# A change to a kernel

A Trainium2 kernel in Tile. Each change is traced through the code before it is run; then its result is given, and at the end why.

## The inputs

From the reference program:

~~~python
kernel_name = 'mk_decoder_postln_d1_seqx_r2_0d2d95'
~~~

The reference program's inputs, by name, type and shape:

~~~text
x: float32 [8, 512, 512]
ctx_1024: float32 [8, 512, 512]
mask_BxS2_bf1: bool [8, 512]
L0_attn_ln_w: float32 [512]
L0_attn_ln_b: float32 [512]
L0_attn_in_proj_w: float32 [512, 2048]
L0_attn_conv_w: float32 [1024, 4]
L0_attn_conv_b: float32 [1024]
L0_attn_x_proj_w: float32 [1024, 64]
L0_attn_dt_proj_w: float32 [32, 1024]
L0_attn_dt_proj_b: float32 [1024]
L0_attn_A_log: float32 [1024, 16]
L0_attn_D_param: float32 [1024]
L0_attn_out_proj_w: float32 [1024, 512]
L0_attn_res_scale: float32 [1]
L0_xattn_Wq: float32 [512, 512]
L0_xattn_bq: float32 [512]
L0_xattn_Wk: float32 [512, 512]
L0_xattn_bk: float32 [512]
L0_xattn_Wv: float32 [512, 512]
L0_xattn_bv: float32 [512]
L0_xattn_Wo: float32 [512, 512]
L0_xattn_bo: float32 [512]
L0_ffn_wg: float32 [32, 512]
L0_ffn_w1: float32 [32, 512, 512]
L0_ffn_w2: float32 [32, 512, 512]
L0_ffn_w3: float32 [32, 512, 512]
L0_ffn_sw1: float32 [512, 512]
L0_ffn_sw2: float32 [512, 512]
L0_ffn_sw3: float32 [512, 512]
~~~

## The kernel

This version passes the check below.

~~~python
from contextlib import ExitStack
import concourse.bass as bass
import concourse.tile as tile
from concourse import mybir
from concourse.masks import make_identity
F32 = mybir.dt.float32
I32 = mybir.dt.int32
U8 = mybir.dt.uint8
AF = mybir.ActivationFunctionType
ALU = mybir.AluOpType
AX = mybir.AxisListType
PSUM = bass.MemoryType.PSUM
DRAM = bass.MemoryType.DRAM
P = 128
B, S, D = 8, 512, 512
DC = D // P
EPS = 1e-5
LN_EXP = "natural_log_exp_and_others"
DI = 1024
NST = 16
RANK = 32
CC = DI // P
T = 256
NT_ = T // P
NG = 4
NPB = 3
NH = 16
HD = 32
SC = S // P
E = 32
K = 4
G = 8
EG = E // G
LG = 4
N = B * S
CAP = int(1.25 * N * K / E)
SLOTS = E * CAP
CJ = CAP // P
HALF = CAP // 2
ROW = D + E + 1
def rsqrt(nc, pool, var, n, name):
    v = pool.tile([P, n], F32, tag=f"{name}v")
    nc.vector.tensor_scalar(v, var, EPS, None, ALU.add)
    r = pool.tile([P, n], F32, tag=f"{name}r")
    nc.scalar.activation(r, v, AF.Ln)
    nc.scalar.activation(r, r, AF.Exp, scale=-0.5)
    m = pool.tile([P, n], F32, tag=f"{name}m")
    nc.vector.tensor_tensor(m, v, r, ALU.mult)
    nc.vector.tensor_tensor(m, m, r, ALU.mult)
    nc.vector.tensor_scalar(m, m, -0.5, 1.5, ALU.mult, ALU.add)
    o = pool.tile([P, n], F32, tag=f"{name}o")
    nc.vector.tensor_tensor(o, r, m, ALU.mult)
    return o
def layernorm(nc, pool, tiles, outs, name):
    n = len(tiles)
    mv = pool.tile([P, n, 2], F32, tag=f"{name}mv")
    for j, t in enumerate(tiles):
        st = pool.tile([P, 6], F32, tag=f"{name}st")
        nc.vector.bn_stats(st, t)
        nc.vector.bn_aggr(mv[:, j, :], st)
    r = rsqrt(nc, pool, mv[:, :, 1], n, name)
    for j, (t, o) in enumerate(zip(tiles, outs)):
        nc.vector.tensor_scalar(o, t, mv[:, j, 0:1], r[:, j : j + 1], ALU.subtract, ALU.mult)
def layers(ctx, tc, a, x1d, filld, based, xbuf):
    nc = tc.nc
    cp = ctx.enter_context(tc.tile_pool(name="l_const", bufs=1))
    sm = ctx.enter_context(tc.tile_pool(name="l_small", bufs=2))
    gm = ctx.enter_context(tc.tile_pool(name="l_gate", bufs=1))
    p1 = ctx.enter_context(tc.tile_pool(name="l_p1", bufs=1))
    p2 = ctx.enter_context(tc.tile_pool(name="l_p2", bufs=2))
    p3 = ctx.enter_context(tc.tile_pool(name="l_p3", bufs=3))
    bcp = ctx.enter_context(tc.tile_pool(name="l_bc", bufs=4))
    dp = ctx.enter_context(tc.tile_pool(name="l_dram", bufs=2, space=DRAM))
    psm = ctx.enter_context(tc.tile_pool(name="l_psm", bufs=2, space=PSUM))
    psy = ctx.enter_context(tc.tile_pool(name="l_psy", bufs=1, space=PSUM))
    pss = ctx.enter_context(tc.tile_pool(name="l_pss", bufs=2, space=PSUM))
    pso = ctx.enter_context(tc.tile_pool(name="l_pso", bufs=1, space=PSUM))
    ident = cp.tile([P, P], F32, name="l_ident")
    make_identity(nc, ident)
    def const(name, shape, src):
        t = cp.tile(shape, F32, name=f"l_{name}")
        nc.sync.dma_start(t, src)
        return t
    def rows(w):
        return w.rearrange("(c p) f -> p c f", p=P)
    lnw = const("lnw", [P, DC], a["ln_w"])
    lnb = const("lnb", [P, DC], a["ln_b"])
    cw = const("cw", [P, CC, 4], rows(a["conv_w"]))
    cb = const("cb", [P, CC], a["conv_b"])
    w_x = const("w_x", [P, CC, RANK + 2 * NST], rows(a["x_proj_w"]))
    w_dt = const("w_dt", [RANK, DI], a["dt_proj_w"])
    b_dt = const("b_dt", [P, CC], a["dt_proj_b"])
    dpar = const("dpar", [P, CC], a["D_param"])
    rs = const("rs", [P, 1], a["res_scale"].partition_broadcast(P))
    aneg = const("aneg", [P, CC, NST], rows(a["A_log"]))
    nc.scalar.activation(aneg, aneg, AF.Exp)
    nc.vector.tensor_scalar(aneg, aneg, -1.0, None, ALU.mult)
    conv_tail = cp.tile([P, CC, 3], F32, name="l_conv_tail")
    state = cp.tile([P, CC, NST], F32, name="l_state")
    das = [cp.tile([P, NG, T + 1], F32, name=f"l_da{i}") for i in range(2)]
    for da in das:
        nc.gpsimd.memset(da[:, :, 0:1], 0.0)
    bq = const("bq", [P, DC], a["bq"])
    nc.vector.tensor_scalar(bq, bq, HD**-0.5, None, ALU.mult)
    bk = const("bk", [P, DC], a["bk"])
    bv = const("bv", [P, DC], a["bv"].rearrange("(c p) -> p c", p=P))
    bo = const("bo", [P, D], a["bo"].partition_broadcast(P))
    wg = const("wg", [P, DC, E], rows(a["wg"]))
    ones = cp.tile([P, P], F32, name="l_ones")
    nc.gpsimd.memset(ones, 1.0)
    before = cp.tile([P, P], F32, name="l_before")
    nc.gpsimd.affine_select(
        out=before, in_=ones, pattern=[[1, P]], compare_op=ALU.is_gt, fill=0.0, base=0, channel_multiplier=-1
    )
    lower = cp.tile([P, G, G], F32, name="l_lower")
    nc.gpsimd.affine_select(
        out=lower,
        in_=ones[:, 0 : G * G].rearrange("p (g j) -> p g j", g=G),
        pattern=[[1, G], [-1, G]],
        compare_op=ALU.is_gt,
        fill=0.0,
        base=0,
        channel_multiplier=0,
    )
    early = cp.tile([P, SC, E], F32, name="l_early")
    nc.gpsimd.iota(
        early, pattern=[[0, SC], [-1, E]], base=E, channel_multiplier=0, allow_small_or_imprecise_dtypes=True
    )
    first = cp.tile([P, SC, E], F32, name="l_first")
    nc.gpsimd.iota(
        first, pattern=[[0, SC], [CAP, E]], base=-SLOTS, channel_multiplier=0, allow_small_or_imprecise_dtypes=True
    )
    taken = cp.tile([P, SC + 1, E], F32, name="l_taken")
    nc.gpsimd.memset(taken, 0.0)
    qas, kas = [], []
    for i in range(NPB):
        qas.append(cp.tile([P, S], F32, name=f"l_qa{i}"))
        kas.append(cp.tile([P, S], F32, name=f"l_ka{i}"))
        for t in (qas[i], kas[i]):
            for r0 in (HD, 2 * HD + HD):
                nc.gpsimd.memset(t[r0 : r0 + HD], 1.0)
    va = cp.tile([P, SC, NH // 2, 3 * HD], F32, name="l_va")
    nc.gpsimd.memset(va[:, :, :, HD : 2 * HD], 1.0)
    mu8 = p3.tile([P, D], F32, tag="row", name="mu8").bitcast(U8)[0:B, 0:S]
    nc.sync.dma_start(mu8, a["mask"])
    fl = p3.tile([P, D], F32, tag="row", name="fl")
    nc.vector.tensor_copy(fl[0:B, :], mu8)
    nc.vector.tensor_scalar(fl[0:B, :], fl[0:B, :], -1.0, 1e8, ALU.add, ALU.mult)
    nc.sync.dma_start(filld, fl[0:B, :])
    def big(tag, name):
        return p1.tile([P, SC * ROW], F32, tag=tag, name=name)
    def quad(tag, name):
        return big(tag, name)[:, 0 : DC * S].rearrange("p (c t) -> p c t", c=DC)
    zero = big("s3", "zero")[:, 0:ROW]
    nc.gpsimd.memset(zero, 0.0)
    nc.gpsimd.iota(zero.bitcast(I32)[:, D + E :], pattern=[[0, 1]], base=N, channel_multiplier=1)
    nc.sync.dma_start(based[N : N + P, :], zero[:, 0:D])
    def clear(e):
        nc.sync.dma_start(
            xbuf[e * CAP : (e + 1) * CAP, :].rearrange("(j p) d -> p j d", p=P),
            zero.unsqueeze(1).to_broadcast([P, CJ, ROW]),
        )
    def pieces():
        w_in, w_out = rows(a["in_proj_w"]), rows(a["out_proj_w"])
        xs = [w_in[:, :, 2 * q * P : 2 * (q + 1) * P] for q in range(CC // 2)]
        zs = [w_in[:, :, DI + 2 * q * P : DI + 2 * (q + 1) * P] for q in range(CC // 2)]
        outs = [w_out[:, 2 * q : 2 * q + 2, :] for q in range(CC // 2)]
        n = B * (S // T)
        order = list(xs)
        for i in range(n):
            order += (outs if i else []) + zs + (xs if i + 1 < n else [])
        order += outs
        got = None
        for src in order + [None]:
            nxt = None
            if src is not None:
                nxt = p2.tile([P, 4 * 2 * P], F32, tag="wm", name="wm").rearrange(
                    "p (c f) -> p c f", c=src.shape[1]
                )
                nc.sync.dma_start(nxt, src)
            if got is not None:
                yield got
            got = nxt
    piece = pieces()
    def load_x(b, t, f):
        f["xt"] = xt = p1.tile([P, NT_, D], F32, tag="xt", name="xt")
        nc.sync.dma_start(xt, a["x"][b, t * T : (t + 1) * T, :].rearrange("(j p) d -> p j d", p=P))
    def norm_x(f):
        xt = f["xt"]
        f["xn"] = xn = p1.tile([P, NT_, D], F32, tag="o", name="xn")
        layernorm(nc, sm, [xt[:, j, :] for j in range(NT_)], [xn[:, j, :] for j in range(NT_)], "ln1")
    def flip_x(f):
        xn = f["xn"]
        f["xnT"] = xnT = p1.tile([P, DC, T], F32, tag="xnT", name="xnT")
        f["xs"] = {}
        for q in range(DC // 2):
            ps = psm.tile([P, 2, T], F32, tag="mm", name="ps_t")
            for i in range(2):
                dc = 2 * q + i
                for j in range(NT_):
                    nc.tensor.transpose(ps[:, i, j * P : (j + 1) * P], xn[:, j, dc * P : (dc + 1) * P], ident)
                nc.scalar.activation(
                    xnT[:, dc, :], ps[:, i, :], AF.Identity, bias=lnb[:, dc : dc + 1], scale=lnw[:, dc : dc + 1]
                )
    def project(f, name):
        w = next(piece)
        ps = psm.tile([P, 2, T], F32, tag="mm", name=name)
        for i in range(2):
            for dc in range(DC):
                nc.tensor.matmul(
                    ps[:, i, :],
                    w[:, dc, i * P : (i + 1) * P],
                    f["xnT"][:, dc, :],
                    start=(dc == 0),
                    stop=(dc == DC - 1),
                )
        return ps
    def convolve(t, q, f):
        c0 = 2 * q
        ps = project(f, "ps_x")
        xp = p1.tile([P, 2, T + 3], F32, tag="xp", name="xp")
        if t == 0:
            nc.gpsimd.memset(xp[:, :, 0:3], 0.0)
        else:
            nc.gpsimd.tensor_copy(xp[:, :, 0:3], conv_tail[:, c0 : c0 + 2, :])
        nc.scalar.copy(xp[:, :, 3:], ps)
        if t < S // T - 1:
            nc.gpsimd.tensor_copy(conv_tail[:, c0 : c0 + 2, :], xp[:, :, T : T + 3])
        f["xs"][q] = xs = p2.tile([P, 2, T], F32, tag="xs", name="xs", bufs=6)
        for i in range(2):
            c = c0 + i
            acc = xs[:, i, :]
            nc.scalar.activation(acc, xp[:, i, 0:T], AF.Identity, bias=cb[:, c : c + 1], scale=cw[:, c, 0:1])
            for k in range(1, 4):
                nc.vector.scalar_tensor_tensor(
                    acc, xp[:, i, k : k + T], cw[:, c, k : k + 1], acc, ALU.mult, ALU.add
                )
    def gate_x(q, f):
        if q == 0:
            f["zs"] = p1.tile([P, CC, T], F32, tag="zs", name="zs")
        nc.scalar.copy(f["zs"][:, 2 * q : 2 * q + 2, :], project(f, "ps_z"))
    def silu(*tiles):
        for v in tiles:
            tc.keep_in_program_order(nc.scalar.activation(v, v, AF.Silu))
        tc.keep_in_program_order(nc.scalar.preload_act_table_set(LN_EXP))
    def x_proj(f):
        psd = psm.tile([P, 2, T], F32, tag="mm", name="ps_d")
        for c in range(CC):
            nc.tensor.matmul(
                psd[0:64, 0, :], w_x[:, c, :], f["xs"][c // 2][:, c % 2, :], start=(c == 0), stop=(c == CC - 1)
            )
        f["xd"] = xd = p1.tile([64, T], F32, tag="xd", name="xd")
        nc.scalar.copy(xd, psd[0:64, 0, :])
        f["scr"] = scr = dp.tile([2 * NST, T], F32, tag="scr", name="scr")
        nc.sync.dma_start(scr, xd[RANK : RANK + 2 * NST, :])
    def bcast(f, g):
        got = []
        for r0 in (g * NG, NST + g * NG):
            got.append(bcp.tile([P, NG, T], F32, tag="bc", name="bc"))
            nc.sync.dma_start(got[-1], f["scr"][r0 : r0 + NG, :].partition_broadcast(P))
        return got
    def prepare(q, f):
        ps = psm.tile([P, 2, T], F32, tag="mm", name="ps_dt")
        u = p1.tile([P, 2, T], F32, tag="u", name="u")
        dt = p2.tile([P, 2, T], F32, tag="dt", name="dt")
        for i in range(2):
            c = 2 * q + i
            nc.tensor.matmul(
                ps[:, i, :], w_dt[:, c * P : (c + 1) * P], f["xd"][0:RANK, :], start=True, stop=True
            )
            nc.scalar.activation(u[:, i, :], ps[:, i, :], AF.Abs, bias=b_dt[:, c : c + 1])
            nc.scalar.activation(dt[:, i, :], ps[:, i, :], AF.Relu, bias=b_dt[:, c : c + 1])
        nc.scalar.activation(u, u, AF.Exp, scale=-1.0)
        l = p1.tile([P, 2, T], F32, tag="l", name="l")
        nc.scalar.activation(l, u, AF.Ln, bias=1.0)
        w = dtx = p2.tile([P, 2, T], F32, tag="dtx", name="dtx")
        nc.scalar.activation(w, u, AF.Identity, bias=1.0)
        nc.vector.scalar_tensor_tensor(w, w, -1.0, u, ALU.add, ALU.subtract)
        nc.vector.tensor_tensor(l, l, w, ALU.subtract)
        nc.vector.tensor_tensor(dt, dt, l, ALU.add)
        nc.vector.tensor_tensor(dtx, dt, f["xs"][q], ALU.mult)
        return dt, dtx
    def scan(t, c, g, ready, bc, da):
        i = c % 2
        dt, dtx = ready
        last = state[:, c, g * NG : (g + 1) * NG].unsqueeze(2)
        for n in range(NG):
            nc.scalar.activation(
                da[:, n, 1:], dt[:, i, :], AF.Exp, scale=aneg[:, c, g * NG + n : g * NG + n + 1]
            )
        h = p3.tile([P, NG, T + 1], F32, tag="h", name="h", bufs=4)
        if t == 0:
            nc.gpsimd.memset(h[:, :, 0:1], 0.0)
        else:
            nc.gpsimd.tensor_copy(h[:, :, 0:1], last)
        steps = h[:, :, 1:]
        nc.vector.tensor_tensor(steps, dtx[:, i, :].unsqueeze(1).to_broadcast([P, NG, T]), bc[0], ALU.mult)
        flat = h.rearrange("p n t -> p (n t)")
        nc.vector.tensor_tensor_scan(flat, da.rearrange("p n t -> p (n t)"), flat, 0.0, ALU.mult, ALU.add)
        if t < S // T - 1:
            nc.vector.tensor_copy(last, h[:, :, T : T + 1])
        return h
    def collect(c, g, h, bc, py):
        steps = h[:, :, 1:]
        nc.vector.tensor_tensor(steps, steps, bc[1], ALU.mult)
        for n in range(NG):
            s = (g * NG + n, c % 2)
            nc.tensor.matmul(py[:, c % 2, :], ident, h[:, n, 1:], start=(s == (0, 0)), stop=(s == (NST - 1, 1)))
    def gated(q, f, py):
        xs, zs = f["xs"].pop(q), f["zs"]
        for i in range(2):
            c = 2 * q + i
            nc.vector.scalar_tensor_tensor(
                xs[:, i, :], xs[:, i, :], dpar[:, c : c + 1], py[:, i, :], ALU.mult, ALU.add
            )
        pair = slice(2 * q, 2 * q + 2)
        nc.vector.tensor_tensor(zs[:, pair, :], zs[:, pair, :], xs, ALU.mult)
    def back(b, t, f):
        yg = f["zs"]
        o = p1.tile([P, NT_, D], F32, tag="o", name="o")
        outs = [o[:, j, :] for j in range(NT_)]
        pos = [psm.tile([P, D], F32, tag="mm", name="po") for j in range(NT_)]
        for q in range(CC // 2):
            w = next(piece)
            for j in range(NT_):
                for i in range(2):
                    c = 2 * q + i
                    nc.tensor.matmul(
                        pos[j], yg[:, c, j * P : (j + 1) * P], w[:, i, :], start=(c == 0), stop=(c == CC - 1)
                    )
        for j in range(NT_):
            x = p3.tile([P, D], F32, tag="row", name="xj")
            nc.sync.dma_start(x, a["x"][b, t * T + j * P : t * T + (j + 1) * P, :])
            nc.scalar.mul(x, x, 2.0)
            nc.vector.scalar_tensor_tensor(outs[j], pos[j], rs, x, ALU.mult, ALU.add)
        layernorm(nc, sm, outs, outs, "ln2")
        for j in range(NT_):
            r0 = b * S + t * T + j * P
            nc.sync.dma_start(x1d[r0 : r0 + P, :], outs[j])
    loaded = {}
    def load(name):
        loaded[name] = w = p2.tile([P, DC, D], F32, tag="wa", name="wa")
        nc.sync.dma_start(w, rows(a[name]))
    def new(shape, name):
        return gm.tile([P, SC, *shape], F32, tag=name, name=name)
    def wide(t, shape):
        return t.to_broadcast([P, SC, *shape])
    def pick(b, x2t, x2T):
        pl = psm.tile([P, SC, E], F32, tag="mm", name="ps_l")
        for j in range(SC):
            for dc in range(DC):
                nc.tensor.matmul(
                    pl[:, j, :], x2T[:, dc, j * P : (j + 1) * P], wg[:, dc, :], start=(dc == 0), stop=(dc == DC - 1)
                )
        m1 = new([1], "g_m1")
        nc.vector.tensor_reduce(m1, pl, AX.X, ALU.max)
        sc = new([E], "g_sc")
        nc.vector.tensor_tensor(sc, pl, wide(m1, [E]), ALU.subtract)
        nc.scalar.activation(sc, sc, AF.Exp)
        nc.vector.tensor_reduce(m1, sc, AX.X, ALU.add)
        nc.vector.reciprocal(m1, m1)
        nc.vector.tensor_tensor(sc, sc, wide(m1, [E]), ALU.mult)
        gs = new([G], "g_gs")
        nc.vector.tensor_reduce(gs.unsqueeze(3), sc.rearrange("p j (g e) -> p j g e", g=G), AX.X, ALU.max)
        rank = new([G], "g_rank")
        for j in range(SC):
            other = gs[:, j : j + 1, :].to_broadcast([P, G, G])
            own = gs[:, j, :].unsqueeze(2).to_broadcast([P, G, G])
            eq = gm.tile([P, G, G], F32, tag="g_eq", name="g_eq")
            nc.vector.tensor_tensor(eq, other, own, ALU.is_equal)
            nc.vector.tensor_tensor(eq, eq, lower, ALU.mult)
            gt = gm.tile([P, G, G], F32, tag="g_gt", name="g_gt")
            nc.vector.tensor_tensor(gt, other, own, ALU.is_gt)
            nc.vector.tensor_tensor(gt, gt, eq, ALU.add)
            nc.vector.tensor_reduce(rank[:, j, :].unsqueeze(2), gt, AX.X, ALU.add)
        nc.vector.tensor_scalar(rank, rank, float(LG), None, ALU.is_lt)
        kept = rank.unsqueeze(3).to_broadcast([P, SC, G, EG])
        work = new([E], "g_work")
        w4 = work.rearrange("p j (g e) -> p j g e", g=G)
        nc.vector.tensor_tensor(w4, sc.rearrange("p j (g e) -> p j g e", g=G), kept, ALU.mult)
        nc.vector.tensor_scalar(rank, rank, -1.0, None, ALU.add)
        nc.vector.tensor_tensor(w4, w4, kept, ALU.add)
        picked = []
        w = new([K], "g_w")
        for k in range(K):
            nc.vector.tensor_reduce(w[:, :, k : k + 1], work, AX.X, ALU.max)
            oh = gm.tile([P, SC, E], F32, tag=f"g_oh{k}", name="g_oh")
            nc.vector.tensor_tensor(
                oh, work, wide(w[:, :, k : k + 1], [E]), ALU.is_equal
            )
            nc.vector.tensor_tensor(oh, oh, early, ALU.mult)
            m2 = new([1], "g_m2")
            nc.vector.tensor_reduce(m2, oh, AX.X, ALU.max)
            nc.vector.tensor_tensor(oh, early, wide(m2, [E]), ALU.is_equal)
            if k < K - 1:
                nc.vector.scalar_tensor_tensor(work, oh, -4.0, work, ALU.mult, ALU.add)
            picked.append(oh)
        ws = new([1], "g_ws")
        nc.vector.tensor_reduce(ws, w, AX.X, ALU.add)
        nc.vector.tensor_scalar(ws, ws, 1e-9, None, ALU.add)
        nc.vector.reciprocal(ws, ws)
        any_ = new([E], "g_any")
        nc.vector.tensor_tensor(any_, picked[0], picked[1], ALU.add)
        nc.vector.tensor_tensor(any_, any_, picked[2], ALU.add)
        nc.vector.tensor_tensor(any_, any_, picked[3], ALU.add)
        nc.vector.tensor_tensor(sc, sc, any_, ALU.mult)
        nc.vector.tensor_tensor(x2t[:, :, D : D + E], sc, wide(ws, [E]), ALU.mult)
        nc.gpsimd.iota(
            x2t.bitcast(I32)[:, :, D + E :], pattern=[[P, SC], [0, 1]], base=b * S, channel_multiplier=1
        )
        return picked, any_
    def place(x2t, picked, any_):
        flat = any_.rearrange("p j e -> p (j e)")
        pb = psm.tile([P, SC * E], F32, tag="mm", name="ps_b")
        nc.tensor.matmul(pb, before, flat, start=True, stop=True)
        pn = psm.tile([P, SC * E], F32, tag="mm", name="ps_n")
        nc.tensor.matmul(pn, ones, flat, start=True, stop=True)
        for j in range(SC):
            nc.vector.tensor_tensor(taken[:, j + 1, :], taken[:, j, :], pn[:, j * E : (j + 1) * E], ALU.add)
        pos = new([E], "g_pos")
        nc.vector.tensor_tensor(
            pos, pb.rearrange("p (j e) -> p j e", j=SC), taken[:, 0:SC, :], ALU.add
        )
        nc.vector.tensor_copy(taken[:, 0, :], taken[:, SC, :])
        fits = new([E], "g_fits")
        nc.vector.tensor_scalar(fits, pos, float(CAP), None, ALU.is_lt)
        nc.vector.tensor_tensor(pos, pos, first, ALU.add)
        nc.vector.tensor_tensor(pos, pos, fits, ALU.mult)
        ds_ = new([K], "g_ds")
        for k in range(K):
            nc.vector.tensor_tensor(picked[k], picked[k], pos, ALU.mult)
            nc.vector.tensor_reduce(ds_[:, :, k : k + 1], picked[k], AX.X, ALU.add)
        dest = gm.tile([P, SC, K], I32, tag="g_dest", name="dest")
        nc.vector.tensor_scalar(dest, ds_, float(SLOTS), None, ALU.add)
        for j in range(SC):
            for k in range(K):
                nc.gpsimd.indirect_dma_start(
                    out=xbuf,
                    out_offset=bass.IndirectOffsetOnAxis(ap=dest[:, j, k : k + 1], axis=0),
                    in_=x2t[:, j, :],
                    in_offset=None,
                    bounds_check=SLOTS - 1,
                    oob_is_err=False,
                )
    def units(b):
        st = {}
        todo = []
        def unit(weight):
            return lambda fn: todo.append((weight, fn))
        @unit(0)
        def _():
            load("Wv")
            st["cT"] = cT = quad("s2", "cT")
            nc.sync.dma_start(cT, rows(a["ctx"][b]))
            st["mk"] = mk = p1.tile([P, S], U8, tag="mk", name="mk")
            nc.sync.dma_start(mk, a["mask"][b : b + 1, :].to_broadcast([P, S]))
            st["x1T"] = quad("s1", "x1T")
        def fetch(j):
            st["xr"] = xr = p3.tile([P, D], F32, tag="row", name="xr")
            nc.sync.dma_start(xr, x1d[b * S + j * P : b * S + (j + 1) * P, :])
        def flip(j):
            if j == 0:
                fetch(0)
            xr = st["xr"]
            if j + 1 < SC:
                fetch(j + 1)
            ps = psm.tile([P, DC, P], F32, tag="mm", name="ps_tr")
            for dc in range(DC):
                nc.tensor.transpose(ps[:, dc, :], xr[:, dc * P : (dc + 1) * P], ident)
            nc.scalar.copy(st["x1T"][:, :, j * P : (j + 1) * P], ps)
        def dense(lhs, rhs):
            ps = psm.tile([P, S], F32, tag="mm", name="ps_p")
            for dc in range(DC):
                nc.tensor.matmul(ps, lhs(dc), rhs(dc), start=(dc == 0), stop=(dc == DC - 1))
            return ps
        def values(pc):
            if pc == 0:
                load("Wk")
            w, cT = loaded["Wv"], st["cT"]
            ps = dense(lambda dc: cT[:, dc, pc * P : (pc + 1) * P], lambda dc: w[:, dc, :])
            nc.scalar.copy(
                va[:, pc].rearrange("p i (j d) -> p i j d", d=HD)[:, :, 0:3:2, :],
                ps.rearrange("p (i j d) -> p i j d", j=2, d=HD),
            )
        def keys(oc):
            if oc == 0:
                load("Wq")
                st["kT"] = quad("s4", "kT")
            w, cT = loaded["Wk"], st["cT"]
            ps = dense(lambda dc: w[:, dc, oc * P : (oc + 1) * P], lambda dc: cT[:, dc, :])
            nc.vector.scalar_tensor_tensor(
                st["kT"][:, oc, :], ps, bk[:, oc : oc + 1], st["mk"], ALU.add, ALU.mult
            )
        def queries(oc):
            if oc == 0:
                load("Wo")
                st["qT"] = quad("s3", "qT")
            w, x1T = loaded["Wq"], st["x1T"]
            ps = dense(lambda dc: w[:, dc, oc * P : (oc + 1) * P], lambda dc: x1T[:, dc, :])
            nc.scalar.activation(
                st["qT"][:, oc, :], ps, AF.Identity, bias=bq[:, oc : oc + 1], scale=HD**-0.5
            )
        def spread(i):
            n = (b * NH // 2 + i) % NPB
            st[i] = qa, ka = qas[n], kas[n]
            for j in range(2):
                r0, r1 = (i % 2) * 2 * HD + j * HD, j * 2 * HD
                nc.sync.dma_start(qa[r1 : r1 + HD, :], st["qT"][r0 : r0 + HD, i // 2, :])
                nc.sync.dma_start(ka[r1 : r1 + HD, :], st["kT"][r0 : r0 + HD, i // 2, :])
                nc.sync.dma_start(ka[r1 + HD : r1 + HD + 1, :], filld[b : b + 1, :])
        def maximum(i, lt):
            qa, ka = st[i]
            if lt == 0:
                st["mx", i] = p2.tile([P, SC, 2], F32, tag="mx", name="mx")
            ps = pss.tile([P, 2, S], F32, tag="sc", name="ps_s")
            for j in range(2):
                r = slice(j * 2 * HD, j * 2 * HD + HD + 1)
                nc.tensor.matmul(ps[:, j, :], qa[r, lt * P : (lt + 1) * P], ka[r, :], start=True, stop=True)
            nc.vector.tensor_reduce(st["mx", i][:, lt, :].unsqueeze(2), ps, AX.X, ALU.max)
        def negate(i):
            mx = st.pop(("mx", i))
            pm = psm.tile([P, S], F32, tag="mm", name="ps_m")
            for lt in range(SC):
                nc.tensor.transpose(pm[0:2, lt * P : (lt + 1) * P], mx[:, lt, :], ident)
            nm = p3.tile([P, D], F32, tag="row", name="nm")
            nc.scalar.mul(nm[0:2, :], pm[0:2, :], -1.0)
            for j in range(2):
                r0 = j * 2 * HD + HD + 1
                nc.sync.dma_start(st[i][0][r0 : r0 + 1, :], nm[j : j + 1, :])
        def weigh(i, kc):
            qa, ka = st[i]
            ps = pss.tile([P, 2, S], F32, tag="sc", name="ps_t")
            for j in range(2):
                r = slice(j * 2 * HD, j * 2 * HD + HD + 2)
                nc.tensor.matmul(ps[:, j, :], ka[r, kc * P : (kc + 1) * P], qa[r, :], start=True, stop=True)
            st["eT", i, kc] = eT = p2.tile([P, 2, S], F32, tag="eT", name="eT")
            nc.scalar.activation(eT, ps, AF.Exp)
        def gather(i, kc):
            if kc == 0:
                st["po"] = pso.tile([P, S], F32, tag="po", name="po")
                if i == 0:
                    st["attT"] = quad("s2", "attT")
            po, eT = st["po"], st.pop(("eT", i, kc))
            for j in range(2):
                nc.tensor.matmul(
                    po[j * 2 * HD : (j + 1) * 2 * HD, :],
                    va[:, kc, i, j * HD : (j + 2) * HD],
                    eT[:, j, :],
                    start=(kc == 0),
                    stop=(kc == SC - 1),
                )
            if kc < SC - 1:
                return
            raw = p3.tile([P, D], F32, tag="row", name="raw")
            nc.scalar.copy(raw, po)
            if i % 2 == 0:
                st["total"] = p1.tile([P, S], F32, tag="total", name="total")
            attT, total, oc = st["attT"], st["total"], i // 2
            for j in range(2):
                r0, r1 = (0, HD) if j == 0 else (3 * HD, 2 * HD)
                to = slice((i % 2) * 2 * HD + j * HD, (i % 2) * 2 * HD + (j + 1) * HD)
                nc.sync.dma_start(attT[to, oc, :], raw[r0 : r0 + HD, :])
                nc.sync.dma_start(total[to, :], raw[r1 : r1 + HD, :])
        def divide(oc):
            attT, total = st["attT"], st["total"]
            r = p3.tile([P, D], F32, tag="row", name="r")
            nc.scalar.activation(r, total, AF.Ln)
            nc.scalar.activation(r, r, AF.Exp, scale=-1.0)
            nc.vector.tensor_tensor(total, total, r, ALU.mult)
            nc.vector.scalar_tensor_tensor(total, total, -2.0, r, ALU.add, ALU.mult)
            nc.vector.scalar_tensor_tensor(
                attT[:, oc, :], attT[:, oc, :], -1.0, total, ALU.mult, ALU.mult
            )
        def output(lt):
            if lt == 0:
                st["x2t"] = big("s1", "x2t").rearrange("p (j r) -> p j r", j=SC)
                st["x2"] = [st["x2t"][:, j, 0:D] for j in range(SC)]
            xr = st["xr"]
            if lt + 1 < SC:
                fetch(lt + 1)
            w, attT = loaded["Wo"], st["attT"]
            pp = dense(lambda dc: attT[:, dc, lt * P : (lt + 1) * P], lambda dc: w[:, dc, :])
            nc.vector.tensor_tensor(xr, pp, xr, ALU.add)
            nc.vector.tensor_tensor(st["x2"][lt], xr, bo, ALU.add)
            if lt == SC - 1:
                layernorm(nc, sm, st["x2"], st["x2"], "ln3")
        def flip2(j):
            if j == 0:
                load("sw3")
                st["x2T"] = quad("s4", "x2T")
            ps = psm.tile([P, DC, P], F32, tag="mm", name="ps_tr")
            for dc in range(DC):
                nc.tensor.transpose(ps[:, dc, :], st["x2"][j][:, dc * P : (dc + 1) * P], ident)
            nc.scalar.copy(st["x2T"][:, :, j * P : (j + 1) * P], ps)
        def hidden(name, ic):
            x2T = st["x2T"]
            if name == "sw1" and ic == 0:
                st["hT"] = quad("s3", "hT")
            if name == "sw3" and ic == 0:
                load("sw2")
            w, hT = loaded[name], st["hT"]
            ps = dense(lambda dc: w[:, dc, ic * P : (ic + 1) * P], lambda dc: x2T[:, dc, :])
            if name == "sw3":
                nc.vector.tensor_tensor(hT[:, ic, :], hT[:, ic, :], ps, ALU.mult)
                return
            nc.scalar.copy(hT[:, ic, :], ps)
            if ic == DC - 1:
                silu(hT)
        def shared(j):
            w, hT = loaded["sw2"], st["hT"]
            pz = dense(lambda dc: hT[:, dc, j * P : (j + 1) * P], lambda dc: w[:, dc, :])
            z = p3.tile([P, D], F32, tag="row", name="z")
            nc.vector.tensor_tensor(z, pz, st["x2"][j], ALU.add)
            r0 = b * S + j * P
            nc.sync.dma_start(based[r0 : r0 + P, :], z)
        def add(weight, fn, *args):
            todo.append((weight, lambda: fn(*args)))
        for j in range(SC):
            add(0.5, flip, j)
        for j in range(SC):
            add(3.4, values, j)
        for j in range(DC):
            add(3.4, keys, j)
        for j in range(DC):
            add(3.4, queries, j)
        add(0, spread, 0)
        add(0, spread, 1)
        pairs, ahead = NH // 2, SC + 2
        late = []
        def max_at(m):
            if late:
                add(0.4, negate, late.pop())
            if m < pairs * SC:
                add(0.9, maximum, m // SC, m % SC)
                if m % SC == SC - 1:
                    late.append(m // SC)
        for m in range(ahead):
            max_at(m)
        add(0, load, "sw1")
        for n in range(pairs * SC + 4):
            i, k = n // SC, n % SC
            if k == 0 and i + 2 < pairs:
                add(0, spread, i + 2)
            max_at(n + ahead)
            if i < pairs:
                add(0.9, weigh, i, k)
            if 0 < n <= pairs * SC:
                add(0.9, gather, (n - 1) // SC, (n - 1) % SC)
            if n > 3 and (n - 3) % (2 * SC) == 0:
                add(0, divide, (n - 3) // (2 * SC) - 1)
        add(0, fetch, 0)
        for lt in range(SC):
            add(3.4, output, lt)
        for j in range(SC):
            add(0.5, flip2, j)
        def first_gate():
            st["picked"] = pick(b, st["x2t"], st["x2T"])
        for ic in range(DC):
            add(3.4, hidden, "sw1", ic)
            if ic == 0:
                add(1.5, first_gate)
        for ic in range(DC):
            add(3.4, hidden, "sw3", ic)
        add(0.5, lambda: place(st["x2t"], *st["picked"]))
        for j in range(SC):
            add(3.4, shared, j)
        return todo
    load("Wo")
    rep = p3.tile([P, D], F32, tag="row", name="rep")
    psb = psm.tile([P, D], F32, tag="mm", name="ps_bo")
    for dc in range(DC):
        nc.vector.tensor_copy(rep[:, dc * P : (dc + 1) * P], bv[:, dc : dc + 1].to_broadcast([P, P]))
        nc.tensor.matmul(
            psb, rep[:, dc * P : (dc + 1) * P], loaded["Wo"][:, dc, :], start=(dc == 0), stop=(dc == DC - 1)
        )
    nc.vector.tensor_tensor(bo, bo, psb, ALU.add)
    chunks = [(b, t) for b in range(B) for t in range(S // T)]
    steps = [(q, g, i) for q in range(CC // 2) for g in range(NST // NG) for i in range(2)]
    f = {}
    load_x(0, 0, f)
    norm_x(f)
    flip_x(f)
    for q in range(CC // 2):
        convolve(0, q, f)
    silu(*f["xs"].values())
    x_proj(f)
    bc, ready, n = bcast(f, 0), prepare(0, f), 0
    old, side = None, []
    def work(k):
        front = 13.7 if k == 1 else 3.4 if 2 <= k < 6 or k in (11, 14, 17, 20, 25) else 1.0 if k == 10 else 0.0
        return 1.75 + front
    for i, (b, t) in enumerate(chunks):
        nf = {}
        after = chunks[i + 1] if i + 1 < len(chunks) else None
        if t == 0 and b:
            side, spent = units(b - 1), 0.0
            own = [work(k) for k in range(len(steps))] * 2
            whole = sum(own) + sum(w for w, _ in side)
        py = None
        for k, (q, g, ci) in enumerate(steps):
            if ci == 0:
                if (q, g) != (CC // 2 - 1, NST // NG - 1):
                    bcn = bcast(f, (g + 1) % (NST // NG))
                else:
                    bcn = bcast(nf, 0) if after else None
            h = scan(t, 2 * q + ci, g, ready, bc, das[n % 2])
            n += 1
            if k % 8 == 0:
                if k:
                    gated(q - 1, f, py)
                elif old:
                    gated(CC // 2 - 1, old[2], old[3])
                py = psy.tile([P, 2, T], F32, tag="py", name="py")
            collect(2 * q + ci, g, h, bc, py)
            if ci == 1:
                bc = bcn
            if k % 8 == 4:
                if q + 1 < CC // 2:
                    nxt_ready = prepare(q + 1, f)
                elif after:
                    nxt_ready = prepare(0, nf)
            if k % 8 == 7:
                ready = nxt_ready
            if k == 1 and old:
                back(*old[:3])
            if 2 <= k < 6:
                gate_x(k - 2, f)
            if k == 6:
                silu(f["zs"])
            if after:
                if k == 6:
                    load_x(*after, nf)
                if k == 8:
                    norm_x(nf)
                if k == 10:
                    flip_x(nf)
                if k in (11, 14, 17, 20):
                    convolve(after[1], (k - 11) // 3, nf)
                if k == 24:
                    silu(*nf["xs"].values())
                if k == 25:
                    x_proj(nf)
            if side and (k >= 4 or t):
                at = t * len(steps) + k + 1
                while side and spent + sum(own[:at]) <= whole * at / len(own):
                    w, fn = side.pop(0)
                    spent += w
                    fn()
            if i < 2 and k % 2:
                clear(i * E // 2 + k // 2)
        while t and side:
            side.pop(0)[1]()
        old = (b, t, f, py)
        f = nf
    gated(CC // 2 - 1, old[2], old[3])
    back(*old[:3])
    for _, fn in units(B - 1):
        fn()
def experts(ctx, tc, a, xbuf, based):
    nc = tc.nc
    cp = ctx.enter_context(tc.tile_pool(name="e_const", bufs=1))
    wp = ctx.enter_context(tc.tile_pool(name="e_w", bufs=2))
    p2 = ctx.enter_context(tc.tile_pool(name="e_p2", bufs=2))
    psh = ctx.enter_context(tc.tile_pool(name="e_psh", bufs=4, space=PSUM))
    pst = ctx.enter_context(tc.tile_pool(name="e_pst", bufs=2, space=PSUM))
    pso = ctx.enter_context(tc.tile_pool(name="e_pso", bufs=2, space=PSUM))
    ident = cp.tile([P, P], F32, name="e_ident")
    make_identity(nc, ident)
    def load(e):
        got = []
        xe = p2.tile([P, CJ, ROW], F32, tag="xe", name="xe")
        nc.sync.dma_start(xe, xbuf[e * CAP : (e + 1) * CAP, :].rearrange("(j p) d -> p j d", p=P))
        got.append(xe)
        for n in ("w1", "w3", "w2"):
            w = wp.tile([P, DC, D], F32, tag=n, name=n)
            nc.sync.dma_start(w, a[n][e].rearrange("(c p) f -> p c f", p=P))
            got.append(w)
        return got
    nxt = load(0)
    for e in range(E):
        xe, w1, w3, w2 = nxt
        nxt = load(e + 1) if e + 1 < E else None
        xT = p2.tile([P, DC, CAP], F32, tag="xT", name="xT")
        for j in range(CJ):
            ps = pst.tile([P, D], F32, tag="tr", name="ps_t")
            for dc in range(DC):
                nc.tensor.transpose(ps[:, dc * P : (dc + 1) * P], xe[:, j, dc * P : (dc + 1) * P], ident)
            nc.vector.tensor_copy(xT[:, :, j * P : (j + 1) * P], ps.rearrange("p (c t) -> p c t", c=DC))
        hT = p2.tile([P, DC, CAP], F32, tag="hT", name="hT")
        for ic in range(DC):
            for hf in range(2):
                cols = slice(hf * HALF, (hf + 1) * HALF)
                p_1 = psh.tile([P, HALF], F32, tag="h", name="ps_h1")
                for dc in range(DC):
                    nc.tensor.matmul(
                        p_1, w1[:, dc, ic * P : (ic + 1) * P], xT[:, dc, cols], start=(dc == 0), stop=(dc == DC - 1)
                    )
                p_3 = psh.tile([P, HALF], F32, tag="h", name="ps_h3")
                for dc in range(DC):
                    nc.tensor.matmul(
                        p_3, w3[:, dc, ic * P : (ic + 1) * P], xT[:, dc, cols], start=(dc == 0), stop=(dc == DC - 1)
                    )
                nc.scalar.activation(hT[:, ic, cols], p_1, AF.Silu)
                nc.vector.tensor_tensor(hT[:, ic, cols], hT[:, ic, cols], p_3, ALU.mult)
        for j in range(CJ):
            po = pso.tile([P, D], F32, tag="po", name="po")
            for ic in range(DC):
                nc.tensor.matmul(
                    po, hT[:, ic, j * P : (j + 1) * P], w2[:, ic, :], start=(ic == 0), stop=(ic == DC - 1)
                )
            y = p2.tile([P, D], F32, tag="y", name="y", bufs=2 * CJ)
            nc.scalar.activation(y, po, AF.Identity, scale=xe[:, j, D + e : D + e + 1])
            nc.gpsimd.indirect_dma_start(
                out=based,
                out_offset=bass.IndirectOffsetOnAxis(ap=xe.bitcast(I32)[:, j, D + E :], axis=0),
                in_=y,
                in_offset=None,
                bounds_check=N + P - 1,
                compute_op=ALU.add,
            )
def finish(ctx, tc, based, out):
    nc = tc.nc
    sm = ctx.enter_context(tc.tile_pool(name="c_small", bufs=4))
    pp = ctx.enter_context(tc.tile_pool(name="c_p", bufs=4))
    tc.keep_in_program_order(nc.scalar.preload_act_table_set(LN_EXP))
    for i in range(B):
        rows = slice(i * S, (i + 1) * S)
        acc = pp.tile([P, SC, D], F32, tag="acc", name="acc")
        nc.sync.dma_start(acc, based[rows, :].rearrange("(j p) d -> p j d", p=P))
        o = pp.tile([P, SC, D], F32, tag="o", name="o")
        layernorm(nc, sm, [acc[:, j, :] for j in range(SC)], [o[:, j, :] for j in range(SC)], "ln4")
        nc.scalar.dma_start(out[rows, :].rearrange("(j p) d -> p j d", p=P), o)
def program(tc, a, out):
    nc = tc.nc
    with tc.tile_pool(name="dram", bufs=1, space=DRAM) as dram:
        x1d = dram.tile([N, D], F32, name="x1d")
        filld = dram.tile([B, S], F32, name="filld")
        based = dram.tile([N + P, D], F32, name="based")
        xbuf = dram.tile([SLOTS, ROW], F32, name="xbuf")
        nc.scalar.preload_act_table_set(LN_EXP)
        with ExitStack() as ctx:
            layers(ctx, tc, a, x1d, filld, based, xbuf)
        with ExitStack() as ctx:
            experts(ctx, tc, a, xbuf, based)
        with ExitStack() as ctx:
            finish(ctx, tc, based, out)
def kernel(**inputs):
    import numpy as np
    import concourse.bacc as bacc
    from concourse.bass_utils import run_bass_kernel_spmd
    names = {"x": "x", "ctx_1024": "ctx", "mask_BxS2_bf1": "mask"}
    def cols(v):
        return v.reshape(-1, P).T
    layouts = {
        "ctx": lambda v: v.transpose(0, 2, 1),
        "mask": lambda v: v.view(np.uint8),
        "ln_w": cols, "ln_b": cols, "conv_b": cols, "dt_proj_b": cols, "D_param": cols, "bq": cols, "bk": cols,
        "Wq": lambda v: v.T, "Wk": lambda v: v.T, "Wv": lambda v: v.T, "Wo": lambda v: v.T, "wg": lambda v: v.T,
    }
    nc = bacc.Bacc("TRN2", target_bir_lowering=False, num_devices=1)
    arrays, args = {}, {}
    for name, v in inputs.items():
        short = names.get(name) or name.split("_", 2)[2]
        v = np.ascontiguousarray(layouts.get(short, lambda v: v)(np.asarray(v)))
        arrays[f"in_{short}"] = v
        args[short] = nc.dram_tensor(f"in_{short}", v.shape, mybir.dt.from_np(v.dtype), kind="ExternalInput").ap()
    out = nc.dram_tensor("out", (N, D), F32, kind="ExternalOutput").ap()
    with tile.TileContext(nc) as tc:
        program(tc, args, out)
    r = run_bass_kernel_spmd(nc, [arrays], core_ids=[0])
    return np.asarray(r.results[0]["out"]).reshape(B, S, D)
~~~

## The check

Each version is built for the chip and then run in the instruction-level simulator with its race detector on. The run must end, and the outputs must be finite and agree with the reference within bounds. A version can fail by a data race, a semaphore race, a deadlock, NaN or inf, wrong values, a read of memory that it has not written, or a refusal by the build. The simulator fills memory that was never written with NaN and refuses most reads of bytes that still belong to an earlier tile. Tile gives a tile its slot at its first write; tiles of one tag take their slots in the order in which the code first writes them, while other ready work may be reordered; a deadlock over slots is found when the kernel is built. The race detector takes semaphore waits and drains, with what follows from them, as order. Queue order serves between TensorE's matmuls and transposes, except in the row-tile case below; on another engine it does not order a compute instruction's write after an earlier compute instruction's read, whatever the distance. It also counts as data races, when nothing orders them, two engines on one PSUM bank and 32-partition quadrant, reads included; two matmuls from different row tiles of one tiling mode into one bank and quadrant; and two Pool instructions in which different Q7 cores both read or both write the same 16 partitions, the cores being counted from each operand's start partition. A wait on an engine's compute instruction covers its earlier compute instructions. Most reads of SBUF or PSUM bytes last written under another tensor's name are refused, padding included.

## Change 1, to the kernel above

~~~diff
--- before.py
+++ after.py
@@ -434,7 +434,7 @@
         nc.vector.tensor_scalar(dest, ds_, float(SLOTS), None, ALU.add)
         for j in range(SC):
             for k in range(K):
-                nc.gpsimd.indirect_dma_start(
+                put = nc.gpsimd.indirect_dma_start(
                     out=xbuf,
                     out_offset=bass.IndirectOffsetOnAxis(ap=dest[:, j, k : k + 1], axis=0),
                     in_=x2t[:, j, :],
@@ -442,6 +442,8 @@
                     bounds_check=SLOTS - 1,
                     oob_is_err=False,
                 )
+                tc.declare_no_dep(put.ins, group="slots", reason="other slots")
+                tc.add_to_no_dep_group("slots", put.ins)
     def units(b):
         st = {}
         todo = []
@@ -810,7 +812,7 @@
                 )
             y = p2.tile([P, D], F32, tag="y", name="y", bufs=2 * CJ)
             nc.scalar.activation(y, po, AF.Identity, scale=xe[:, j, D + e : D + e + 1])
-            nc.gpsimd.indirect_dma_start(
+            put = nc.gpsimd.indirect_dma_start(
                 out=based,
                 out_offset=bass.IndirectOffsetOnAxis(ap=xe.bitcast(I32)[:, j, D + E :], axis=0),
                 in_=y,
@@ -818,6 +820,8 @@
                 bounds_check=N + P - 1,
                 compute_op=ALU.add,
             )
+            tc.declare_no_dep(put.ins, group=f"rows{e}", reason="other rows")
+            tc.add_to_no_dep_group(f"rows{e}", put.ins)
 def finish(ctx, tc, based, out):
     nc = tc.nc
     sm = ctx.enter_context(tc.tile_pool(name="c_small", bufs=4))
~~~

### Trace

1. Hunks, in order.
 - `place`: the scatter's handle is kept as `put`, then `tc.declare_no_dep(put.ins, group="slots", ...)` and `tc.add_to_no_dep_group("slots", put.ins)`. It touches DRAM `xbuf`, with `x2t` and `dest` as sources.
 - `experts`: the accumulating scatter gets the same pair of calls, with group `rows{e}`. It touches DRAM `based`, with `y` and `xe` as sources.
 - No tag, shape, bank or index changes.

2. Meaning of the calls. Each put is declared free of ordering against members already in its group, then joins it. Before, every put into `xbuf` or `based` was ordered against the one before it, since `out=` names the whole tensor. Now that wait goes inside one group. The builder's handling of the calls is not printed; the names and reasons are taken at face value. Order against non-members (`clear`, the load of `xe`, `shared`, the load of `acc`) is not waived.

3. Can two puts in "slots" hit one row of `xbuf`? CAP = int(1.25·4096·4/32) = 640, SLOTS = 20480, `first` = 640e − 20480. For a token that fits, `dest` = pos + 640e − 20480 + 20480 = 640e + pos. `pos` is `pb`, the count of earlier partitions through the strict `before`, plus `taken`, the count of earlier blocks and batches; `taken[:, 0, :]` carries the total on. So pos is unique among the tokens of one expert. For k = 0, 1, 2, `work` loses 4 at the chosen expert, so one token's four experts differ.

4. What about tokens past capacity? `fits` is 0, so `dest` = 0 + SLOTS = 20480, above `bounds_check=SLOTS - 1`, and with `oob_is_err=False` nothing is written. Batch 0, j=0,k=0; a middle batch; batch 7, j=3,k=3: every written row is named once. The 128 puts are disjoint, so "other slots" is true.

5. Do the zero rows written by `clear` still precede the puts? `clear` is a sync DMA outside the group, so its edge to each put stays. The load of `xe` is also outside, so it must still follow all members.

6. Second group: are the rows of one expert distinct? CJ = 640/128 = 5, so e has five puts, j = 0..4, each taking 128 indices from `xe.bitcast(I32)[:, j, D + E :]`. Filled slots hold the token number `b*S + 128j + p`; a token enters one expert once, so these differ.

7. Unfilled slots hold what `clear` wrote: `zero`, with index from `base=N, channel_multiplier=1`, that is 4096 + p. The write is `zero.unsqueeze(1).to_broadcast([P, CJ, ROW])`, so slot 128j + p has index 4096 + p for every j. Within one put the indices are unique; across j they repeat.

8. Does any expert leave two blocks unfilled on one partition? At most 4096·4 = 16384 entries go to 32 experts, a mean of 512. Unless all hold exactly 512, some expert holds c < 512. Its block j=4 (slots 512..639) is wholly unfilled, and block j=3 (384..511) is unfilled at least at p = 127. With c = 500, p = 116..127 of both carry rows 4212..4223. Both puts read, add to and write those rows of `based`.

9. Does another wait order puts j=3 and j=4? `y` has `bufs=2 * CJ` = 10 slots, so the wait for a slot reaches ten puts back. Put 4 waits for its ScalarE `y`, which does not wait for put 3. Both issue from Pool, but the Trainium skill's DMA page says DMAs on one queue are not ordered with each other, and that an accumulate beside another access of the same bytes needs the earlier one's semaphore. Nothing left supplies that.

10. Do values suffer? Spare rows add Identity(po)·0 = 0, and `finish` reads only rows 0..4095 of `based`. A lost add there is invisible in the output. Real rows meet again only across experts, where groups differ and order remains. So the overlap shows as a race, not as wrong numbers.

11. Weighing: the "slots" waiver closes on unique `dest`. "other rows" is false for spare rows 4096 + p, shared by the five puts of an underfilled expert. The forecast is a data race between two accumulating DMAs into `based`. The doubt is whether the detector follows indexed DRAM rows or respects the declaration; if it passes them, values come out right.

Verdict before the run: it fails with a data race (chance of passing: 38 in 100).

### Result

The version failed with a data race.

~~~text
RaceCondition: Single-core race (core 0)
READ(based_59) without proper synchronization with prior op WRITE(based_59) that updates DMASW5_49 to 288, but this READ only waited on DMASW5_49 >= 272. Both are SDMA packets (numbered per (queue, engine) ring, over the whole run, in the order their producers registered them): prior is packet #141 on SWDGE queue 0 (qPoolDynamic) engine 3; current is packet #142 on SWDGE queue 0 (qPoolDynamic) engine 3: same ring (engine 3), but no packet from #141 up to (not including) #142 carries DMB, and a bit on the later packet itself orders nothing before it. Remedy: DMB on the earlier packet (or one be [cut]
Prior Instruction I-22618 :  PL DMACopy wait:S[Activation_49]>=3687 out=[dt.float32@based_59_set:[[512, 4224], [1, 512]]] in=[dt.float32@y_22614_set:[[512, 128], [1, 512]], dt.int32@xe_22257_set+2179:[[2725, 128], [1, 1]], R[Pool_val_4223_22616]] queue=qPoolDynamic mode=Copy oob_is_err=True cce_op=AluOpType.add single_packet=False ant_dge_precooked=False  update:S[DMASW5_49]+=16
Current Instruction I-22628 :  PL DMACopy wait:S[Activation_49]>=3688 out=[dt.float32@based_59_set:[[512, 4224], [1, 512]]] in=[dt.float32@y_22624_set:[[512, 128], [1, 512]], dt.int32@xe_22257_set+2724:[[2725, 128], [1, 1]], R[Pool_val_4223_22626]] queue=qPoolDynamic mode=Copy oob_is_err=True cce_op=AluOpType.add single_packet=False ant_dge_precooked=False  update:S[DMASW6_49]+=16
~~~

## Trying a fix

Steps 7 to 9 hold. Offsets 2179 and 2724 are the index columns of j=3 and j=4; I-22628 accumulates while I-22618's DMASW5_49 has only reached 272 of 288. The message's remedy is cut. Spare slots must write no shared row; bounding at N - 1 supplies that and keeps the waiver.

~~~diff
--- before.py
+++ after.py
@@ -818,5 +818,6 @@
                 in_=y,
                 in_offset=None,
-                bounds_check=N + P - 1,
+                bounds_check=N - 1,
+                oob_is_err=False,
                 compute_op=ALU.add,
             )
~~~

Indices 4096 + p now exceed 4095 and are skipped, so the five puts of one expert touch only distinct token rows. The output reads none of the skipped rows. The scatter in `place` already skips this way, but without an accumulate, so that combination is a risk. Another is that an expert's puts may not wait for every member of the previous expert's group, a race on real rows that this message would have hidden. Chance of passing: 81 in 100.

The patched version passed the check.

The run confirms the skip as a cure: the waiver stays, and no spare row is written. It also shows no missing wait between experts, the forecast's risk. The first text overreads "has only reached 272 of 288": 272 is what the current put waited for, not a value the semaphore was seen at. The patch gives up no overlap. The patched version was not run on a chip.

## Why change 1 failed

The deciding rule is on the Trainium skill's DMA page: on one ring a later read is not ordered after an earlier write, so an accumulate must wait for the earlier semaphore. Before the change, Tile's edge between puts gave that wait.

On a chip the overlap is real, but each spare row gets `po` scaled by a cleared 0, and `finish` reads only rows 0 to 4095, so the output would not change (not run).

The trace in hindsight. The forecast before the change's run was right, and steps 7 to 9 decided it. The printed offsets fit the j=3, j=4 pair of step 8.

Step 11 is false in "shared by the five puts of an underfilled expert": at c = 500 only blocks 3 and 4 hold unfilled slots, and all five do only when c is below 128.

Step 2 took the calls "at face value", a guess the result bears out. Step 11's doubt is settled: the detector reports the race despite the declaration, and it follows indexed rows, since the patched version keeps the `rows{e}` waiver and passes. The patched version also keeps the "slots" group, which supports steps 3 to 5.

To carry over. When a change declares indexed DMAs into one tensor independent, check that no row one member writes, padding or spare rows included, is also accessed by another member, unless some other wait orders the two. An index that the bounds check skips touches no row and may repeat.
